# A change to a kernel

A Trainium2 kernel in raw Bass. Each change is traced through the code before it is run; then its result is given, and at the end why.

## The kernel

This version passes the check below. Parts that the changes do not touch are left out, as marked.

~~~python
from contextlib import ExitStack
import numpy as np
import concourse.bass as bass
from concourse import mybir
ALU = mybir.AluOpType
ACT = mybir.ActivationFunctionType
X = mybir.AxisListType.X
F32 = mybir.dt.float32
F16 = mybir.dt.float16
BF16 = mybir.dt.bfloat16
I32 = mybir.dt.int32
P = 128
class Stage:
    def __init__(self, sem, steps):
        self.sem, self.n, self.at = sem, len(steps), {s: i for i, s in enumerate(steps)}
    def after(self, turn, step):
        return turn * self.n + (self.at[step] + 1)
def two_layer_graph_attention(nc, x, adj, pairs, Wq, bq, Wk, bk, W_seq, a1, a2, W_out, b_out, out):
    N, D = x.shape
    E = pairs.shape[0]
    NB = N // P
    KT = D // P
    H0, H1 = 8, 16
    D0, D1 = D // H0, D // H1
    HW = D1 + 1
    ROW = H1 * HW
    HALF = ROW // 2
    SLOPE, EPS, SELF = 0.2, 1e-5, 1e-7
    LONE = float(np.exp(-SELF))
    TC = E // P
    TAIL = E - TC * P
    T = TC + 1
    CH = 8
    KE = 4
    GE = KE + 1
    GR = 3
    KW = 18 + 32
    FEW = 3
    FAR = 5.0e6
    NONE = 1.0e9
    FEWER = P // 2
    LAST = NB - 4
    SENT = 11
    AGAIN = ((0, 4), (4, 6), (6, 10), (10, 16))
    assert N * N < FAR < 2 ** 23
    with ExitStack() as ctx:
        def sb(name, shape, dt=F32):
            return ctx.enter_context(nc.sbuf_tensor(name, shape, dt))
        def sem(name):
            return ctx.enter_context(nc.semaphore(name))
        def part(buf, off, shape, dt=F32):
            n = 1
            for s in shape:
                n *= s
            words = n * (4 if dt in (F32, I32) else 2) // 4
            ap = buf[:, off:off + words]
            if dt != F32:
                ap = ap.bitcast(dt)
            names = " ".join(f"a{i}" for i in range(len(shape)))
            return ap.rearrange(f"p ({names}) -> p {names}", **{f"a{i}": s for i, s in enumerate(shape[:-1])}) \
                if len(shape) > 1 else ap
        adjbuf = sb("adjT", [P, NB * N // 2])
        arenaA = sb("arenaA", [P, NB * ROW])
# ... lines 64 to 67 left out
        ident = sb("ident", [P, P])
        identh = sb("identh", [P, P], F16)
        ones = sb("ones", [P, P])
        before = sb("before", [P, P])
# ... lines 72 to 122 left out
        a12 = sb("a12", [P, 2, D1])
        ps = ctx.enter_context(nc.psum_tensor("ps", [P, 8, 512], F32))
# ... lines 125 to 156 left out
        wtmp = part(adjbuf, 12 * 1024, [KT, H1, D1])
# ... lines 158 to 179 left out
        c_av, c_we, c_a12 = sem("c_av"), sem("c_we"), sem("c_a12")
# ... lines 181 to 207 left out
        o_load, h_turned, h_evac, z_made, z_neg, z_exp, z_used = (
            sem(n) for n in ("o_load", "h_turned", "h_evac", "z_made", "z_neg", "z_exp", "z_used"))
# ... lines 210 to 214 left out
        A_dve = Stage(sem("A_dve"), [f"hot{c}" for c in range(NCH)] + ["shift", "so", "idx", "prod", "red", "att",
                      "src", "attp", "diag", "eqs", "both", "any", "first", "keep", "code", "far", "mask", "back",
# ... lines 217 to 226 left out
        A_pool = Stage(sem("A_pool"), ["first"])
        O1_pool = Stage(sem("O1_pool"), ["first"])
        O2_pool = Stage(sem("O2_pool"), ["first"])
        O1_dve = Stage(sem("O1_dve"), ["cur", "cidx", "end"])
        O2_dve = Stage(sem("O2_dve"), ["cur", "cidx", "blank", "keep", "rec", "end"])
        owner_zero, owner_clear = sem("owner_zero"), sem("owner_clear")
        B_pool = Stage(sem("B_pool"), ["first"])
        C_pool = Stage(sem("C_pool"), ["first"])
        L_dve = Stage(sem("L_dve"), ["seqh", "Fh"] + [f"{k}{j}" for j in range(NB) for k in ("t1_", "t2_", "p_")]
                      + ["rd", "hid", "end"])
        L_pe = Stage(sem("L_pe"), [f"j{j}" for j in range(NB)])
        c_eb = sem("c_eb")
        cnt_made, cnt_summed, bad_made, bad_summed, flag_made = (
            sem(n) for n in ("cnt_made", "cnt_summed", "bad_made", "bad_summed", "flag_made"))
        span_made, keys_spread, keys_saved, edges_made = (
            sem(n) for n in ("span_made", "keys_spread", "keys_saved", "edges_made"))
        tab_store, e_arg, e_exp, e_mul, e_agg, e_rec, e_hid = (
            sem(n) for n in ("tab_store", "e_arg", "e_exp", "e_mul", "e_agg", "e_rec", "e_hid"))
        e_gather = [sem(f"e_gather{k}") for k in range(GR)]
        sp_arg = sem("sp_arg")
        e_first = [sem("e_first0"), sem("e_first1")]
        s1_split, mxe_made = sem("s1_split"), sem("mxe_made")
        self_arg, self_made, self_exp, self_kept = (sem(n) for n in ("self_arg", "self_made", "self_exp", "self_kept"))
        own_laid, e_own, hot_made, late_link = (sem(n) for n in ("own_laid", "e_own", "hot_made", "late_link"))
        e_link = sem("e_link")
        opened = sem("opened")
        e_cap, stat, z_sum = sem("e_cap"), sem("stat"), sem("z_sum")
        def every_tile(eng, body, count):
            with eng.Fori(0, T) as u:
                with eng.If(u * P < count):
                    body(u)
        def misfits(eng):
            eng.wait_ge(flag_made, 1)
            return eng.value_load(badi[0:1, 0:1], min_val=0, max_val=4 * P)
        def how_many(eng):
            eng.wait_ge(nv_made, 1)
            return eng.value_load(nvali[0:1, 0:1], min_val=0, max_val=T * P)
        def parts_of(b):
            return ((0, FEW), (FEW, GE)) if b == 0 else ((0, GE),)
        def lots_of(b):
            return tuple((k, k + 1) for k in range(GE)) if b == 0 else ((0, 2), (2, GE))
        def weighed(b, k):
            before_b = sum(len(lots_of(a)) for a in range(b))
            return before_b + 1 + [lo <= k < hi for lo, hi in lots_of(b)].index(True)
        def bank(n, width=512):
            return ps[:, n, 0:width]
        RB = ps[:, 5:8, :].rearrange("p a b -> p (a b)")[:, 0:10 * P].rearrange("p (r e) -> p r e", r=10)
        R0 = ps[:, 6:8, :].rearrange("p a (r e) -> p (a r) e", e=P)
        NW = 2 * KT
        def x_again(b):
            return x_soon[:, b, :] if b < 4 else x_late[:, b, :]
        def turn_banks(b):
            k = 2 * (b % 2)
            return ps[:, k:k + 2, :].rearrange("p a c -> p (a c)").bitcast(F16).rearrange("p (j i) -> p j i", j=NB)
        def last_half(c):
            return bank((7, 0)[c])[:, c * D // 2:(c + 1) * D // 2]
        def half_bank(n):
            return ps[:, (2, 3, 6)[n % 3], 0:D // 2 + H1]
        def sent(b):
            return 16 * ((b - SENT) // 2 + 1)
        rows_of = part(arenaA, 0, [NB, ROW])
        seq = part(arenaA, 0, [NB, H1, HW])
        hid = rows_of[:, :, 0:D]
        x1 = ax
        HC = D // 2 + H1
        Wx = part(stage, 0, [KT, 2, HC])
        xT = part(stage, 2304, [2, KT, P])
        eT = part(arenaB, 0, [2, N])
        p_raw = part(arenaB, 0, [N])
        p_buf = part(arenaB, N, [2, N])
        seqh = part(arenaB, 3 * N, [NB, D1 + 1])
# ... lines 298 to 311 left out
        s1e = part(arenaB, 0, [NB, GE * H1])
        mxe = part(arenaB, NB * GE * H1, [NB, GE * H1])
        span = part(stage, 3328, [2, KE * P], F16)
        spare = adjbuf
        G = part(spare, 6144, [GR, GE * H1, HW])
        Grow = part(spare, 6144, [GR, GE, ROW])
        ehot = part(stage, 0, [2, KE, P])
        earg = part(stage, 2 * KE * P, [3, GE * H1])
        sden = sb("sden", [P, 2, H1])
        s1 = part(scores, 0, [NB, H1])
        s2 = seq[:, :, :, D1]
        gm = sb("gm", [P, 3, H1])
        M2 = sb("M2", [P, H1])
        EF = part(arenaB, 3 * N + NB * (D1 + 1), [4, NB, H1])
# ... lines 326 to 329 left out
        hT = part(spare, 2048, [2, KT, P])
# ... lines 331 to 333 left out
        bo_at = 6144 + GR * GE * ROW
        bo = part(spare, bo_at, [D])
        sa = part(arenaB, 2 * NB * GE * H1, [4, NB, H1])
        selfp = part(arenaB, 2 * NB * GE * H1 + 4 * NB * H1, [NB, H1])
        block = ctx.enter_context(nc.Block())
        @block.sync
        def _(sp):
# ... lines 341 to 362 left out
            sp.dma_start(bq_row, bq.rearrange("(o d) -> o d", o=1).to_broadcast([P, D])).then_inc(c_b, 16)
            sp.dma_start(bk_row[:], bk.rearrange("(o d) -> o d", o=1).to_broadcast([P, D])).then_inc(c_b, 16)
            sp.dma_start(Wse, W_seq.rearrange("(b p) d -> p b d", p=P)).then_inc(c_we, 16)
            sp.dma_start(a12[:, 0, :], a1.rearrange("(o d) -> o d", o=1).to_broadcast([P, D1])).then_inc(c_a12, 16)
            sp.dma_start(a12[:, 1, :], a2.rearrange("(o d) -> o d", o=1).to_broadcast([P, D1])).then_inc(c_a12, 16)
# ... lines 368 to 390 left out
            for q, (lo, hi) in enumerate(AGAIN[1:]):
                sp.dma_start(x_late[:, lo:hi, :],
                             x[lo * P:hi * P, :].rearrange("(b p) d -> p b d", p=P)).then_inc(again[q + 1], 16)
# ... lines 394 to 407 left out
            with sp.If(misfit < 1):
                sp.dma_start(Wo, W_out.rearrange("(b p) d -> p b d", p=P)).then_inc(o_load, 16)
                sp.dma_start(bo, b_out.rearrange("(o d) -> o d", o=1).to_broadcast([P, D])).then_inc(o_load, 16)
# ... lines 411 to 414 left out
            with sp.If(0 < misfit):
# ... lines 416 to 421 left out
                sp.dma_start(eB[:, 0, :], etab[0, 0:1, :].to_broadcast([P, N])).then_inc(c_eb, 16)
                sp.dma_start(eB[:, 1, :], etab[1, 0:1, :].to_broadcast([P, N])).then_inc(c_eb, 16)
                with sp.Fori(1, H1) as h:
                    sp.wait_ge(L_dve.sem, L_dve.after(h - 1, f"t2_{NB - 1}"))
                    sp.dma_start(eB[:, 0, :], etab[0, bass.ds(h, 1), :].to_broadcast([P, N])).then_inc(c_eb, 16)
                    sp.dma_start(eB[:, 1, :], etab[1, bass.ds(h, 1), :].to_broadcast([P, N])).then_inc(c_eb, 16)
                sp.wait_ge(L_dve.sem, L_dve.n * H1)
                sp.dma_start(Wo, W_out.rearrange("(b p) d -> p b d", p=P)).then_inc(o_load, 16)
                sp.dma_start(bo, b_out.rearrange("(o d) -> o d", o=1).to_broadcast([P, D])).then_inc(o_load, 16)
# ... lines 431 to 439 left out
        def _(pool):
            g = nc.gpsimd
            g.memset(ident[:], 0.0).then_inc(masks, 1)
            g.memset(ones[:], 1.0).then_inc(masks, 1)
            g.memset(bias[:, 0:1], SELF).then_inc(masks, 1)
            g.memset(bias[:, 1:2], EPS).then_inc(masks, 1)
            g.iota(iota[:], [[1, N]], base=1, channel_multiplier=0,
                   allow_small_or_imprecise_dtypes=True).then_inc(masks, 1)
            g.iota(rowid[:], [[P, NB]], base=0, channel_multiplier=1,
                   allow_small_or_imprecise_dtypes=True).then_inc(masks, 1)
            g.iota(gid[:], [[1, 1]], base=0, channel_multiplier=1,
                   allow_small_or_imprecise_dtypes=True).then_inc(masks, 1)
            pool.wait_ge(masks, 7)
            g.affine_select(out=ident[:], in_=ident[:], compare_op=ALU.not_equal, fill=1.0, base=0,
                            pattern=[[-1, P]], channel_multiplier=1).then_inc(masks, 1)
            g.affine_select(out=before[:], in_=ones[:], compare_op=ALU.is_gt, fill=0.0, base=0,
                            pattern=[[-1, P]], channel_multiplier=1).then_inc(masks, 1)
            g.affine_select(out=below[:], in_=ones[:], compare_op=ALU.is_gt, fill=0.0, base=0,
                            pattern=[[1, P]], channel_multiplier=-1).then_inc(masks, 1)
            pool.wait_ge(masks, 10)
            g.tensor_copy(identh[:], ident[:]).then_inc(masks, 1)
            pool.wait_ge(idx_made, 1)
            for t in range(T):
                g.indirect_dma_start(out=avals[:, t:t + 1], out_offset=None, in_=adj_flat,
                                     in_offset=bass.IndirectOffsetOnAxis(ap=aidx[:, t:t + 1], axis=0)
                                     ).then_inc(c_av, 16)
            g.tensor_copy(nearer[:], before[:]).then_inc(masks, 1)
            g.memset(lower[:], 0.0).then_inc(masks, 1)
            pool.wait_ge(masks, 13)
            g.memset(nearer[FEWER:P, 0:FEWER], 0.0).then_inc(masks, 1)
            g.memset(lower[FEWER:P, :], -1.0).then_inc(masks, 1)
            pool.wait_ge(pair_step.sem, pair_step.after(0, "cur"))
            for w in range(2):
                g.indirect_dma_start(out=xso[:, w, :], out_offset=None, in_=x,
                                     in_offset=bass.IndirectOffsetOnAxis(ap=curi[:, w:w + 1], axis=0)
                                     ).then_inc(c_so, 16)
            def pass_gate(k, stage, step):
                g.tensor_tensor(gate[:, k:k + 1], ones[:, 0:1], ones[:, 1:2], ALU.mult).then_inc(stage.sem, 1)
            def loop_a(u):
                pool.wait_ge(A_dve.sem, A_dve.after(u, "idx"))
                pass_gate(0, A_pool, "first")
                for w, src in ((0, x), (1, x)):
# ... lines 482 to 484 left out
            def loop_put(u):
                pool.wait_ge(O1_dve.sem, O1_dve.after(u, "cidx"))
                pass_gate(1, O1_pool, "first")
# ... lines 488 to 490 left out
            def loop_get(u):
                pool.wait_ge(O2_dve.sem, O2_dve.after(u, "blank"))
                pass_gate(2, O2_pool, "first")
# ... lines 494 to 496 left out
            def loop_b(u):
                pool.wait_ge(B_dve.sem, B_dve.after(u, "idx"))
                pass_gate(2, B_pool, "first")
                g.indirect_dma_start(out=mg[:], out_offset=None, in_=mtab,
                                     in_offset=bass.IndirectOffsetOnAxis(ap=curi[:, 0:1], axis=0)).then_inc(b_m, 16)
            def loop_c(u):
                pool.wait_ge(C_dve.sem, C_dve.after(u, "idx"))
                pass_gate(3, C_pool, "first")
# ... lines 505 to 524 left out
            with pool.If(misfit < 1):
                pool.wait_ge(tab_store, 16 * NB)
                for b in range(NB):
                    if b % 4 == 0:
                        pool.wait_ge(edges_made, b // 4 + 1)
                    if b >= GR:
                        pool.wait_ge(e_agg, b - GR + 1)
                    for k in range(GE):
                        landed = e_first[k // FEW] if b == 0 else e_gather[b % GR]
                        source = near[:, b:b + 1] if k == 0 else eidx[:, b * KE + k - 1:b * KE + k]
                        g.indirect_dma_start(out=Grow[:, b % GR, k, :], out_offset=None, in_=seqtab,
# ... lines 536 to 538 left out
        def _(pe):
# ... lines 540 to 549 left out
            def multiply(b, lo, hi):
                if lo == 0 and b < SENT:
                    pe.wait_ge(row_evac, 2 * (b + 1))
                if lo == 0 and b >= SENT:
                    pe.wait_ge(row_sent[b % 2], sent(b))
                if lo == 0:
                    if b >= 2:
                        pe.wait_ge(ax_saved, b - 1)
                for j in range(lo, hi):
                    if b == 0:
                        pe.wait_ge(low_done, j + 1)
                    for w in range(2):
                        ins = t.matmul(bank(4 + b % 2), adjT[:, b, j, :], xsplit[:, w, j, :],
                                       start=(j == 0 and w == 0), stop=(j == NB - 1 and w == 1))
                if hi == NB:
                    ins.then_inc(ax_made, 1)
            def turn_weights():
                pe.wait_ge(c_w, 32)
                for g in range(NW):
                    if g >= 2:
                        pe.wait_ge(w_evac_a, g - 1)
                    for n in range(4):
                        ins = t.transpose(bank(6 + g % 2)[:, n * P:(n + 1) * P],
                                          Wraw[:, g // KT, n, (g % KT) * P:(g % KT + 1) * P], ident[:])
# ... lines 574 to 584 left out
            def pair_turn():
                pe.wait_ge(c_so, 32)
                for w in range(2):
                    for k in range(KT):
                        ins = t.transpose(bank(6 + w)[:, k * P:(k + 1) * P], xso[:, w, k * P:(k + 1) * P], ident[:])
                ins.then_inc(so_turned, 1)
            def pair_qk():
                for w in range(2):
                    pe.wait_ge(so_evac, w + 1)
                    for k in range(KT):
                        ins = t.matmul(bank(6 + w), xsoT[:, w, k, :], WT[:, w, k, :], start=(k == 0),
                                       stop=(k == KT - 1))
                    ins.then_inc(qk_made, 1)
            def pair_rows():
# ... lines 599 to 605 left out
                t.transpose(ps[:, 1, 0:P], Ue[:], ident[:]).then_inc(rows_made, 1)
# ... lines 607 to 653 left out
            def loop_a(u):
# ... lines 655 to 662 left out
                for w in range(2):
                    for k in range(KT):
                        ins = t.transpose(ps[:, 1 + w, k * P:(k + 1) * P], xso[:, w, k * P:(k + 1) * P], ident[:])
                ins.then_inc(M_.sem, 1)
                pe.wait_ge(S_.sem, S_.after(u, "xT1"))
                for w in range(2):
                    for k in range(KT):
                        t.matmul(bank(3 + w), xsoT[:, w, k, :], WT[:, w, k, :], start=(k == 0), stop=False)
                    ins = t.matmul(bank(3 + w), ones[0:1, :], pair_bias[w][0:1, :], start=False, stop=True)
# ... lines 672 to 689 left out
            def loop_c(u):
                pe.wait_ge(C_dve.sem, C_dve.after(u, "wx"))
                for b in range(NB):
                    if b >= 8:
                        pe.wait_ge(C_dve.sem, C_dve.after(u, f"add{b - 8}"))
                    t.matmul(bank(b % 8), wide[:, b * P:(b + 1) * P], xso[:, 0, :],
# ... lines 696 to 703 left out
            def correct(b):
                pe.wait_ge(scaled, b + 1)
                t.matmul(bank(4 + b % 2), wide0[:, b * P:(b + 1) * P], xwh[:, 1, :],
                         start=False, stop=True, skip_group_check=True).then_inc(corr_made, 1)
            def turn_x1(b):
# ... lines 709 to 711 left out
                for k in range(KT):
                    ins = t.transpose(bank(b % 2)[:, k * P:(k + 1) * P], x1[:, b, k * P:(k + 1) * P], ident[:])
                ins.then_inc(x_turned, 1)
            def make_seq(b):
                pe.wait_ge(x_evac, b + 1)
                for s in range(2):
                    n = 2 * b + s
                    if n >= 3:
                        pe.wait_ge(s12_saved, n - 2)
                    for k in range(KT):
                        ins = t.matmul(half_bank(n), xT[:, b % 2, k, :], Wx[:, k, s, :], start=(k == 0),
                                       stop=(k == KT - 1))
                    ins.then_inc(seq_made, 1)
            def spread_keys(b):
                pe.wait_ge(span_made, b + 1)
                pe.wait_ge(s1_split, b + 1)
                if b >= 1:
                    pe.wait_ge(keys_saved, b)
                for k in range(KE):
                    ins = t.matmul(ps[:, 7, k * KW:(k + 1) * KW], span[:, b % 2, k * P:(k + 1) * P], ek[:, b, :],
                                   start=True, stop=True, skip_group_check=True)
                ins.then_inc(keys_spread, 1)
            def turn_hidden(b):
                if b >= 2:
                    pe.wait_ge(h_evac, b - 1)
                for k in range(KT):
                    ins = t.transpose(bank(4 + b % 2)[:, k * P:(k + 1) * P], hid[:, b, k * P:(k + 1) * P], ident[:])
                ins.then_inc(h_turned, 1)
            def project(b):
                if b == 0:
                    pe.wait_ge(o_load, 32)
                pe.wait_ge(bias_laid, b + 1)
                pe.wait_ge(h_evac, b + 1)
                for k in range(KT):
                    ins = t.matmul(bank(6 + b % 2), hT[:, b % 2, k, :], Wo[:, k, :], start=False, stop=(k == KT - 1),
                                   skip_group_check=True)
                ins.then_inc(z_made, 1)
            def project_half(c):
                b = NB - 1
                pe.wait_ge(bias_laid, NB + c)
                pe.wait_ge(h_evac, NB)
                for k in range(KT):
                    ins = t.matmul(last_half(c), hT[:, b % 2, k, :], Wo[:, k, c * D // 2:(c + 1) * D // 2], start=False,
                                   stop=(k == KT - 1), skip_group_check=True)
                ins.then_inc(z_made, 1)
            def pe_dense():
                pe.wait_ge(exps_made, 2)
                for k in range(2):
                    if k:
                        pe.wait_ge(s1_saved, 1)
                    for b in range(NB):
                        ins = t.transpose(ps[0:H1, b // 4, (b % 4) * P:(b % 4 + 1) * P], EF[:, k, b, :], ident[:])
                    ins.then_inc(s1_turned, 1)
                pe.wait_ge(s1_saved, 2)
                with pe.Fori(0, H1) as h:
                    for j in range(NB):
                        pe.wait_ge(L_dve.sem, L_dve.after(h, f"p_{j}"))
                        for b in range(NB):
                            ins = t.matmul(ps[:, b // 8, (b % 8) * (D1 + 1):(b % 8 + 1) * (D1 + 1)],
# ... lines 771 to 773 left out
            def open_bank(k):
                t.matmul(bank(k), identh[:], iota[:, 0:512], start=True, stop=True).then_inc(opened, 1)
            def keep_busy(n):
                for _ in range(n):
                    t.matmul(bank(2), identh[:], iota[:, 0:512], start=True, stop=True)
            def pe_first_norm():
# ... lines 780 to 798 left out
                t.transpose(ps[0:H1, 6, 0:P], gm[:, 0, :], ident[:]).then_inc(g_turned, 1)
                pe.wait_ge(g_diag, 1)
                pe.wait_ge(keys_saved, NB)
                t.matmul(ps[:, 7, 0:H1], ones[0:H1, :], gm[0:H1, 1, :], start=True, stop=True).then_inc(g_all, 1)
                pe.wait_ge(s12_saved, 2 * NB)
                for k in range(4):
                    open_bank(k)
            def pe_second_layer():
                misfit = misfits(pe)
                with pe.If(misfit < 1):
                    for b in range(NB):
                        if b == 1:
                            open_bank(6)
                            open_bank(7)
                        if b >= 2:
                            pe.wait_ge(e_hid, b - 1)
                            turn_hidden(b - 2)
                        if b >= 3:
                            project(b - 3)
                        pe.wait_ge(e_own, b + 1)
                        pe.wait_ge(hot_made, b + 1)
                        for k in range(1, GE):
                            pe.wait_ge(e_mul, weighed(b, k))
                            for c in range(2):
                                ins = t.matmul(bank(2 * (b % 2) + c, HALF), ehot[:, b % 2, k - 1, :],
                                               Grow[:, b % GR, k, c * HALF:(c + 1) * HALF],
                                               start=False, stop=(k == GE - 1), skip_group_check=True)
                        ins.then_inc(e_agg, 1)
                    pe.wait_ge(e_hid, NB - 1)
                    turn_hidden(NB - 2)
                    project(NB - 3)
                    pe.wait_ge(e_hid, NB)
                    turn_hidden(NB - 1)
                    project(NB - 2)
                    for c in range(2):
                        project_half(c)
                with pe.If(0 < misfit):
                    pe_dense()
                    pe.wait_ge(L_dve.sem, L_dve.n * H1)
                    open_bank(6)
                    open_bank(7)
                    for b in range(NB):
# ... lines 841 to 857 left out
        def _(act):
# ... lines 859 to 869 left out
            def high(b):
                s.copy(xsplit[:, 0, b, :], x_in[:, b, :]).then_inc(high_done, 1)
            def save_turned(b):
                for k in range(2):
                    act.wait_ge(row_turned, 2 * b + k + 1)
                    s.copy(adjT[:, b, 8 * k:8 * k + 8, :], turn_banks(b)[:, 8 * k:8 * k + 8, :]).then_inc(row_evac, 1)
            def save_ax(b):
                act.wait_ge(ax_made, b + 1)
                s.copy(ax[:, b, :], bank(4 + b % 2)).then_inc(ax_saved, 1)
# ... lines 879 to 889 left out
            def block_step(b):
                if b + 1 < NB:
                    cast_row(b + 1)
                if b == 15:
                    act.wait_ge(rows_made, 1)
                    s.copy(Up[:], ps[:, 1, 0:P]).then_inc(u_saved, 1)
# ... lines 896 to 898 left out
                if b == 3:
                    for g in range(NW):
                        act.wait_ge(w_turned, g + 1)
                        s.copy(WT[:, g // KT, g % KT, :], bank(6 + g % 2)).then_inc(w_evac_a, 1)
                if b == 13:
                    act.wait_ge(so_turned, 1)
                    for w in range(2):
                        s.copy(xsoT[:, w].rearrange("p k e -> p (k e)"), bank(6 + w)).then_inc(so_evac, 1)
            def last_rows():
# ... lines 908 to 910 left out
                s.activation(pe8[:, 3, :], pe8[:, 2, :], ACT.Exp).then_inc(ex8_made, 1)
                s.activation(pe8[:, 4, :], pe8[:, 0, :], ACT.Exp, scale=-1.0).then_inc(ex8_made, 1)
                s.activation(pe8[:, 5, :], pe8[:, 0, :], ACT.Exp, scale=-1.0, bias=bias[:, 0:1]).then_inc(ex8_made, 1)
# ... lines 914 to 917 left out
            def loop_a(u):
                act.wait_ge(A_pe.sem, A_pe.after(u, "turn"))
                for w in range(2):
                    s.copy(xsoT[:, w].rearrange("p k e -> p (k e)"), bank(1 + w)).then_inc(A_act.sem, 1)
                act.wait_ge(A_pe.sem, A_pe.after(u, "qk"))
                s.copy(ksbm, bank(4)).then_inc(A_act.sem, 1)
            def loop_b(u):
                act.wait_ge(B_dve.sem, B_dve.after(u, "cap"))
                s.activation(attv[:, 1, :], attv[:, 0, :], ACT.Exp).then_inc(B_act.sem, 1)
            def act_many_pairs(count):
# ... lines 928 to 932 left out
                s.activation(rt[:, 1], rt[:, 0], ACT.Exp, scale=-1.0).then_inc(e_made, 1)
                s.activation(rt[:, 2], rt[:, 0], ACT.Exp, scale=-1.0, bias=bias[:, 0:1]).then_inc(e_made, 1)
                act.wait_ge(slow_wload, 16 * (KT + 1))
            def scale_x(b):
                for q, (lo, hi) in enumerate(AGAIN):
                    if b == lo:
# ... lines 939 to 941 left out
                s.activation(bank(4 + b % 2), x_again(b), ACT.Identity,
                             scale=selfw[:, 1, b:b + 1]).then_inc(scaled, 1)
# ... lines 944 to 946 left out
            def save_xT(b):
# ... lines 948 to 950 left out
                s.copy(xT[:, b % 2].rearrange("p k e -> p (k e)"), bank(b % 2)).then_inc(x_evac, 1)
            def save_seq(b):
                for k in range(2):
                    n = 2 * b + k
                    act.wait_ge(seq_made, n + 1)
                    s.copy(seq[:, b, 8 * k:8 * k + 8, 0:D1],
                           half_bank(n)[:, 0:D // 2].rearrange("p (h d) -> p h d", h=8)).then_inc(seq_saved, 1)
                    s.copy((s1, s2)[k][:, b, :], half_bank(n)[:, D // 2:D // 2 + H1]).then_inc(s12_saved, 1)
            def save_keys(b):
                act.wait_ge(keys_spread, b + 1)
                if b == 0:
                    act.wait_ge(summed, 4)
                if b % 4 == 0 and b >= 8:
                    act.wait_ge(edges_made, b // 4 - 1)
                s.copy(kbuf[:, b % 8].rearrange("p k c -> p (k c)"), ps[:, 7, 0:KE * KW]).then_inc(keys_saved, 1)
            def copy_turned(b):
                act.wait_ge(h_turned, b + 1)
                if b >= 2:
                    act.wait_ge(z_made, b - 1)
                s.copy(hT[:, b % 2].rearrange("p k e -> p (k e)"), bank(4 + b % 2)).then_inc(h_evac, 1)
            def lay_bias(b):
                if b == 0:
                    act.wait_ge(o_load, 32)
                    act.wait_ge(opened, 6)
                if b >= 2:
                    act.wait_ge(z_sum, b - 1)
                s.copy(bank(6 + b % 2), bo).then_inc(bias_laid, 1)
            def elu_part(b, measured=0):
                act.wait_ge(z_made, b + 1)
                if b >= 2:
                    act.wait_ge(z_used, b - 1)
                if measured > 0:
                    act.wait_ge(stat, 4 * measured)
                s.activation(zt[:, b % 2, :], bank(6 + b % 2), ACT.Relu, scale=-1.0).then_inc(z_neg, 1)
                act.wait_ge(z_neg, b + 1)
                s.activation(ze[:, b % 2, :], zt[:, b % 2, :], ACT.Exp, scale=-1.0).then_inc(z_exp, 1)
            def lay_half(c):
                if c == 0:
                    act.wait_ge(z_sum, NB - 2)
                else:
                    act.wait_ge(e_hid, NB - 1)
                s.copy(last_half(c), bo[:, c * D // 2:(c + 1) * D // 2]).then_inc(bias_laid, 1)
            def elu_half(c):
# ... lines 994 to 996 left out
                s.activation(zt[:, b % 2, cols], last_half(c), ACT.Relu, scale=-1.0).then_inc(z_neg, 1)
                act.wait_ge(z_neg, NB + c)
                s.activation(ze[:, b % 2, cols], zt[:, b % 2, cols], ACT.Exp, scale=-1.0).then_inc(z_exp, 1)
            def spread_of(b):
# ... lines 1001 to 1003 left out
                s.activation(mv[:, b, 0:1], stats[:, b, 0:1], ACT.Identity, scale=-1.0 / D).then_inc(stat, 1)
                s.activation(stats[:, b, 1:2], stats[:, b, 0:1], ACT.Identity, scale=-float(D) ** -1.5).then_inc(stat, 1)
                act.wait_ge(stat, 4 * b + 3)
                s.activation(zt[:, b % 2, :], x1[:, b, :], ACT.Square, bias=stats[:, b, 1:2], scale=float(D) ** -0.5,
                             accum_out=mv[:, b, 1:2]).then_inc(stat, 1)
            def last_roots(lo, hi, k):
                s.activation(rstd[:, 0, lo:hi], mv[:, lo:hi, 1], ACT.Ln, bias=bias[:, 1:2]).then_inc(log_made, 1)
                act.wait_ge(log_made, k + 1)
                s.activation(rstd[:, 1, lo:hi], rstd[:, 0, lo:hi], ACT.Exp, scale=-0.5).then_inc(last_root, 1)
            def norm_of(b):
                act.wait_ge(last_root, b // 2 + 1)
                s.activation(stats[:, b, 2:3], mv[:, b, 0:1], ACT.Identity, scale=rstd[:, 1, b:b + 1]).then_inc(shift_made, 1)
                act.wait_ge(shift_made, b + 1)
                s.activation(x1[:, b, :], x1[:, b, :], ACT.Identity, bias=stats[:, b, 2:3],
                             scale=rstd[:, 1, b:b + 1]).then_inc(fin_a, 1)
# ... lines 1019 to 1036 left out
                        save_xT(b)
                    if b >= 1:
                        save_seq(b - 1)
                    if b >= 2:
                        save_keys(b - 2)
                save_seq(NB - 1)
                save_keys(NB - 2)
                save_keys(NB - 1)
            def act_second_layer():
                misfit = misfits(act)
                with act.If(misfit < 1):
                    s.preload_act_table_set("natural_log_exp_and_others")
                    act.wait_ge(self_made, 1)
                    s.activation(sa[:, 2], sa[:, 1], ACT.Exp).then_inc(self_exp, 1)
                    for b in range(NB):
                        for lo, hi in parts_of(b):
                            n = b + 1 + (b > 0 or lo > 0)
                            a0, a2 = (earg[:, i, lo * H1:hi * H1] for i in (0, 2))
                            act.wait_ge(e_arg, n)
                            if n >= 2:
                                act.wait_ge(e_exp, n - 1)
                            s.activation(a2, a0, ACT.Relu, scale=-1.0).then_inc(e_cap, 1)
                            act.wait_ge(e_cap, n)
                            s.activation(G[:, b % GR, lo * H1:hi * H1, D1], a2, ACT.Exp, scale=-1.0).then_inc(e_exp, 1)
                        if b >= 2:
                            copy_turned(b - 2)
                        if b >= 4:
                            elu_part(b - 4, b - 5)
                        if b >= 5:
                            spread_of(b - 5)
                        if b >= 2:
                            lay_bias(b - 2)
                        if b >= 6 and b % 2 == 0:
                            act.wait_ge(stat, 4 * (b - 4))
                            last_roots(b - 6, b - 4, b // 2 - 3)
                        if b >= 7:
                            norm_of(b - 7)
                    elu_part(LAST, LAST - 1)
                    spread_of(LAST - 1)
                    copy_turned(NB - 2)
                    lay_bias(NB - 2)
                    act.wait_ge(stat, 4 * LAST)
                    last_roots(LAST - 2, LAST, LAST // 2 - 1)
                    norm_of(LAST - 3)
# ... lines 1081 to 1097 left out
                with act.If(0 < misfit):
                    act.wait_ge(args_made, 1)
                    for k in range(2):
                        s.activation(EF[:, k], z[:, k], ACT.Exp).then_inc(exps_made, 1)
                    act.wait_ge(args_made, 2)
                    s.activation(EF[:, 2], z[:, 0], ACT.Exp).then_inc(exps_made, 1)
                    s.activation(EF[:, 3], z[:, 0], ACT.Exp, scale=SLOPE).then_inc(exps_made, 1)
                    for k in range(2):
                        act.wait_ge(s1_turned, k + 1)
                        s.copy(eT[0:H1, k, :], ps[0:H1, 0:4, :].rearrange("p a b -> p (a b)")).then_inc(s1_saved, 1)
# ... lines 1108 to 1124 left out
        def _(dve):
# ... lines 1126 to 1162 left out
            def score_weights(step):
                k = step // 2
                if step % 2 == 0:
                    link(v.tensor_tensor(wtmp.rearrange("p k h d -> p (k h) d"),
                                         Wse.rearrange("p k (h d) -> p (k h) d", h=H1),
                                         a12[:, k, :].unsqueeze(1).to_broadcast([P, KT * H1, D1]), ALU.mult))
                else:
                    v.tensor_reduce(Wa[:, :, k, :], wtmp, X, ALU.add).then_inc(wa_made, 1)
            def count_pairs():
                dve.wait_ge(c_av, 16 * T)
# ... lines 1173 to 1185 left out
            def place_pairs():
# ... lines 1187 to 1191 left out
                v.tensor_tensor(ohot8.rearrange(half, h=2), c8[:, 0, :].unsqueeze(2).unsqueeze(3).to_broadcast([P, 8, 2, FEWER]),
                                iota[:, 0:FEWER].unsqueeze(1).unsqueeze(1).to_broadcast([P, 8, 2, FEWER]),
# ... lines 1194 to 1204 left out
            def attend():
                dve.wait_ge(c_b, 32)
                dve.wait_ge(qk_made, 2)
                v.tensor_tensor(prod, bank(6), pair_bias[0], ALU.add)
                link(v.tensor_tensor(ksb, bank(7), pair_bias[1], ALU.add))
# ... lines 1210 to 1217 left out
                v.tensor_tensor(diag, ident[:].unsqueeze(1).to_broadcast([P, 10, P]),
                                rowsrc[:].unsqueeze(2).to_broadcast([P, 10, P]), ALU.mult).then_inc(pair_step.sem, 1)
            def weigh_pairs():
# ... lines 1221 to 1225 left out
                v.tensor_tensor(prod8[:, 0:6], R0[:, 2:8, :], same.unsqueeze(1).to_broadcast([P, 6, P]), ALU.mult)
                link(v.tensor_tensor(prod8[:, 6:8], ps[:, 0, 0:2 * P].rearrange("p (r e) -> p r e", r=2),
                                     same.unsqueeze(1).to_broadcast([P, 2, P]), ALU.mult))
# ... lines 1229 to 1246 left out
            def share_pairs():
# ... lines 1248 to 1260 left out
                v.tensor_tensor(vsel[:], lead3[:].unsqueeze(2).to_broadcast([P, 3, NB]),
                                bsel[:].unsqueeze(1).to_broadcast([P, 3, NB]), ALU.mult).then_inc(pair_step.sem, 1)
# ... lines 1263 to 1279 left out
            def weigh_rows():
# ... lines 1281 to 1283 left out
                link(v.tensor_tensor(lone[:], lone[:], tmp[:].unsqueeze(1).to_broadcast([P, 2, NB]), ALU.mult))
# ... lines 1285 to 1324 left out
            def all_listed():
                v.tensor_scalar_add(ek[:, :, 17], rowid[:, 0:1].to_broadcast([P, NB]), 1.0)
# ... lines 1327 to 1334 left out
            def as_slot(tile):
                return tile[:].unsqueeze(1)
            def loop_a(u):
# ... lines 1338 to 1340 left out
                for c in range(NCH):
# ... lines 1342 to 1344 left out
                    v.tensor_tensor(ohot[:, c % 2, 0:n, :], pos[:, c * CH:c * CH + n].unsqueeze(2).to_broadcast([P, n, P]),
                                    iota[:, 0:P].unsqueeze(1).to_broadcast([P, n, P]), ALU.is_equal).then_inc(S.sem, 1)
# ... lines 1347 to 1353 left out
                v.tensor_tensor(prodm, bank(3), ksbm, ALU.mult).then_inc(S.sem, 1)
# ... lines 1355 to 1362 left out
                v.tensor_tensor(diagm, ident[:].unsqueeze(1).to_broadcast([P, 10, P]),
                                rowsrc[:].unsqueeze(2).to_broadcast([P, 10, P]), ALU.mult).then_inc(S.sem, 1)
# ... lines 1365 to 1373 left out
                own("first")
# ... lines 1375 to 1393 left out
                v.tensor_tensor(prod8m, RB[:, 2:10, :], same.unsqueeze(1).to_broadcast([P, H0, P]),
# ... lines 1395 to 1407 left out
                dve.wait_ge(A_pool.sem, A_pool.after(u, "first"))
                v.memset(wv[:, 3:4], 0.0).then_inc(S.sem, 1)
            def loop_put(u):
# ... lines 1411 to 1415 left out
                dve.wait_ge(O1_pool.sem, O1_pool.after(u, "first"))
                dve.wait_ge(S.sem, S.after(u, "cidx"))
                v.memset(wv[:, 3:4], 0.0).then_inc(S.sem, 1)
            def loop_get(u):
# ... lines 1420 to 1427 left out
                dve.wait_ge(O2_pool.sem, O2_pool.after(u, "first"))
# ... lines 1429 to 1435 left out
            def loop_b(u):
# ... lines 1437 to 1445 left out
                dve.wait_ge(B_pool.sem, B_pool.after(u, "first"))
# ... lines 1447 to 1461 left out
            def loop_c(u):
# ... lines 1463 to 1471 left out
                dve.wait_ge(C_pool.sem, C_pool.after(u, "first"))
# ... lines 1473 to 1480 left out
                for b in range(NB):
                    dve.wait_ge(C_pe.sem, C_pe.after(u, f"corr{b}"))
                    v.tensor_tensor(ax[:, b, :], ax[:, b, :], bank(b % 8), ALU.add).then_inc(S.sem, 1)
                own(f"add{NB - 1}")
                v.memset(wv[:, 3:4], 0.0).then_inc(S.sem, 1)
            def many_pairs(count):
# ... lines 1487 to 1513 left out
                tie(v.tensor_tensor(rt[:, 3], rt[:, 1], selfw[:, 1, :].unsqueeze(2).to_broadcast([P, NB, H0]), ALU.mult))
# ... lines 1515 to 1544 left out
            def sum_rows(b):
                dve.wait_ge(corr_made, b + 1)
                dve.wait_ge(ax_saved, b + 1)
                v.scalar_tensor_tensor(ax[:, b, :], ax[:, b, :], nbw[:, b:b + 1], bank(4 + b % 2),
# ... lines 1549 to 1570 left out
            def pick_edges(c, link):
# ... lines 1572 to 1577 left out
                link(v.tensor_tensor(pick[:, 0], kiota.unsqueeze(1).to_broadcast([P, 4 * KE, 16]),
                                     spot[:, 0].unsqueeze(2).to_broadcast([P, 4 * KE, 16]), ALU.is_equal))
# ... lines 1580 to 1603 left out
            def add_elu(b, link=None):
                dve.wait_ge(z_exp, b + 1)
                v.scalar_tensor_tensor(zt2[:, b % 2, :], bank(6 + b % 2), 0.0, ze[:, b % 2, :], ALU.max, ALU.add).then_inc(z_sum, 1)
# ... lines 1607 to 1627 left out
            v.tensor_scalar(gm[0:H1, 1, :], ident[0:H1, 0:H1], gm[0:H1, 2, 0:1], None, ALU.mult).then_inc(g_diag, 1)
# ... lines 1629 to 1633 left out
            mB = M2[:].unsqueeze(1).to_broadcast([P, NB, H1])
            def last_norm(b, roots):
                dve.wait_ge(last_root, roots)
                v.tensor_scalar(x1[:, b, :], x1[:, b, :], mv[:, b, 0:1], rstd[:, 1, b:b + 1], ALU.subtract,
                                ALU.mult).then_inc(fin_a if b < LAST else fin, 1)
            def sums(b):
                k = 2 * (b % 2)
                return ps[:, k:k + 2, 0:HALF].rearrange("p c (h e) -> p c h e", h=8)
            def heads(rows):
                return rows.rearrange("p (c h) e -> p c h e", c=2)
            def own_share(b):
                dve.wait_ge(self_kept, 1)
                dve.wait_ge(opened, 4)
                if b >= 2:
                    dve.wait_ge(e_hid, b - 1)
                v.tensor_tensor(sums(b), heads(seq[:, b]),
                                heads(selfp[:, b].unsqueeze(2)).to_broadcast([P, 2, 8, HW]), ALU.mult).then_inc(own_laid, 1)
            def add_nearest(b):
                dve.wait_ge(own_laid, b + 1)
                dve.wait_ge(e_mul, weighed(b, 0))
                v.tensor_tensor(sums(b), sums(b), heads(G[:, b % GR, 0:H1]), ALU.add).then_inc(e_own, 1)
            def finish(b):
                dve.wait_ge(e_agg, b + 1)
                v.reciprocal(sden[:, b % 2].rearrange("p (c h) -> p c h", c=2), sums(b)[:, :, :, D1]).then_inc(e_rec, 1)
                dve.wait_ge(e_rec, b + 1)
                v.tensor_tensor(heads(hid[:, b, :].rearrange("p (h d) -> p h d", h=H1)), sums(b)[:, :, :, 0:D1],
                                heads(sden[:, b % 2].unsqueeze(2)).to_broadcast([P, 2, 8, D1]), ALU.mult).then_inc(e_hid, 1)
            def self_args():
                v.tensor_tensor(sa[:, 1], s1, mB, ALU.add).then_inc(self_arg, 1)
                dve.wait_ge(self_arg, 3)
                v.scalar_tensor_tensor(sa[:, 3], sa[:, 1], SLOPE, sa[:, 1], ALU.mult, ALU.max).then_inc(self_arg, 1)
                dve.wait_ge(self_arg, 4)
                v.tensor_tensor(sa[:, 0], sa[:, 2], sa[:, 3], ALU.subtract).then_inc(self_arg, 1)
                v.tensor_tensor(mxe[:, :, 0:H1], sa[:, 3], lacks[:].unsqueeze(2).to_broadcast([P, NB, H1]),
                                ALU.add).then_inc(mxe_made, 1)
                dve.wait_ge(self_arg, 5)
                v.tensor_scalar_min(sa[:, 1], sa[:, 0], 0.0).then_inc(self_made, 1)
            def largest(c):
                rows = "p b (k h) -> p b k h"
                some = mxe[:, 4 * c:4 * c + 4, H1:].rearrange(rows, k=KE)
                v.tensor_tensor(some, s1e[:, 4 * c:4 * c + 4, H1:].rearrange(rows, k=KE),
                                M2[:].unsqueeze(1).unsqueeze(1).to_broadcast([P, 4, KE, H1]), ALU.add).then_inc(mxe_made, 1)
                dve.wait_ge(mxe_made, 2 * c + 3)
                v.scalar_tensor_tensor(some, some, SLOPE, some, ALU.mult, ALU.max).then_inc(mxe_made, 1)
            def arguments(b, lo, hi):
                first, most = (w[:, b, lo * H1:hi * H1] for w in (s1e, mxe))
                a0, a1_ = (earg[:, n, lo * H1:hi * H1] for n in range(2))
                v.tensor_tensor(a0, first, G[:, b % GR, lo * H1:hi * H1, D1], ALU.add).then_inc(sp_arg, 1)
# ... lines 1682 to 1694 left out
            def sparse():
# ... lines 1696 to 1698 left out
                largest(0)
                dve.wait_ge(self_exp, 1)
                v.tensor_tensor(selfp, sa[:, 2], deg[:, 1, :].unsqueeze(2).to_broadcast([P, NB, H1]),
                                ALU.mult).then_inc(self_kept, 1)
                dve.wait_ge(seq_made, 2 * NB)
                dve.wait_ge(x_evac, NB)
                dve.wait_ge(tab_store, 16 * NB)
                late(v.memset(seq[:, :, :, D1:HW], 1.0))
                def one_hots(b):
                    v.tensor_tensor(ehot[:, b % 2], iota[:, 0:P].unsqueeze(1).to_broadcast([P, KE, P]),
                                    erow[:, b * KE:(b + 1) * KE].unsqueeze(2).to_broadcast([P, KE, P]),
                                    ALU.is_equal).then_inc(hot_made, 1)
                def weigh(b, lo, hi):
                    dve.wait_ge(e_exp, b + 1 + (b > 0 or lo > 0))
                    for first, last in lots_of(b):
                        if not lo <= first < hi:
                            continue
                        some = G[:, b % GR, first * H1:last * H1]
                        v.tensor_tensor(some[:, :, 0:D1], some[:, :, 0:D1],
                                        some[:, :, D1:HW].to_broadcast([P, (last - first) * H1, D1]),
                                        ALU.mult).then_inc(e_mul, 1)
                        if first == 0:
                            add_nearest(b)
                own_share(0)
                one_hots(0)
                for lo, hi in parts_of(0):
                    dve.wait_ge(e_first[lo // FEW], 16 * (hi - lo))
                    arguments(0, lo, hi)
                    weigh(0, lo, hi)
                for b in range(1, NB):
                    if b == 1:
                        own_share(1)
                        one_hots(1)
                    dve.wait_ge(e_gather[b % GR], 16 * GE * (b // GR + (b % GR > 0)))
                    arguments(b, 0, GE)
                    if b >= 2:
                        own_share(b)
                        one_hots(b)
                    weigh(b, 0, GE)
                    finish(b - 1)
# ... lines 1739 to 1755 left out
            def dense():
                ties = [0]
                def tie(ins):
                    ties[0] += 1
                    ins.then_inc(e_link, 1)
                    dve.wait_ge(e_link, ties[0])
# ... lines 1762 to 1771 left out
                tie(v.memset(seqh[:, :, D1:D1 + 1], 1.0))
                with dve.Fori(0, H1) as h:
# ... lines 1774 to 1776 left out
                    v.tensor_scalar_mul(seqh[:, :, 0:D1], rows_of[:, :, bass.ds(h * HW, D1)], 1.0).then_inc(L.sem, 1)
                    v.tensor_scalar_mul(Fh.unsqueeze(3), EF[:, 2:4, :, bass.ds(h, 1)], 1.0).then_inc(L.sem, 1)
# ... lines 1779 to 1793 left out
                    O = ps[:, 0:2, 0:8 * (D1 + 1)].rearrange("p a (b d) -> p a b d", b=8)
                    v.reciprocal(rden.unsqueeze(3), O[:, :, :, D1:D1 + 1]).then_inc(L.sem, 1)
                    own("rd")
                    for a in range(2):
                        ins = v.tensor_tensor(hid[:, 8 * a:8 * a + 8, bass.ds(h * D1, D1)], O[:, a, :, 0:D1],
                                              rden[:, a, :].unsqueeze(2).to_broadcast([P, 8, D1]), ALU.mult)
                    ins.then_inc(L.sem, 1)
                    own("hid")
# ... lines 1802 to 1835 left out
~~~

## The check

Each version is built for the chip and then run in the instruction-level simulator with its race detector on. The run must end, and the outputs must be finite and agree with the reference within bounds. A version can fail by a data race, a semaphore race, a deadlock, NaN or inf, wrong values, a read of memory that it has not written, or a refusal by the build. The simulator fills memory that was never written with NaN and refuses most reads of bytes that still belong to an earlier tile.

## Change 1, to the kernel above

~~~diff
--- before.py
+++ after.py
@@ -41,6 +41,7 @@
     FEWER = P // 2
     LAST = NB - 4
     SENT = 11
+    FLIGHT = 3
     AGAIN = ((0, 4), (4, 6), (6, 10), (10, 16))
     assert N * N < FAR < 2 ** 23
     with ExitStack() as ctx:
@@ -460,6 +461,8 @@
             g.tensor_copy(identh[:], ident[:]).then_inc(masks, 1)
             pool.wait_ge(idx_made, 1)
             for t in range(T):
+                if t >= FLIGHT:
+                    pool.wait_ge(c_av, 16 * (t - FLIGHT + 1))
                 g.indirect_dma_start(out=avals[:, t:t + 1], out_offset=None, in_=adj_flat,
                                      in_offset=bass.IndirectOffsetOnAxis(ap=aidx[:, t:t + 1], axis=0)
                                      ).then_inc(c_av, 16)
~~~

### Trace

1. The diff by hunk.
   - Hunk 1 adds the Python constant `FLIGHT = 3`. It touches no buffer or semaphore.
   - Hunk 2 adds, in the Pool queue's gather loop over `t in range(T)`, `pool.wait_ge(c_av, 16 * (t - FLIGHT + 1))` for `t >= FLIGHT`. It touches semaphore `c_av`, and by ordering the gathers into `avals[:, t:t + 1]` from `adj_flat` by `aidx[:, t:t + 1]`.

2. Hunk 1, names. Is `FLIGHT` visible where it is used? It is set in the function body beside `SENT`, and the Pool function is nested there, so it is a readable closure name. The printed lines show no other use of the name.

3. Hunk 2, does the branch run at all? `T = TC + 1` with `TC = E // P`, and the value of E is not printed. `A_dve` has steps `hot{c}` for `NCH` chunks, `CH = 8` columns each. `loop_a` alternates `ohot[:, c % 2, 0:n, :]`, so more than one chunk is expected and T should exceed 8. The line that sets `NCH` is left out, so T > 3 is likely but not certain.

4. Who increments `c_av`? The printed increments are the gathers, each `.then_inc(c_av, 16)`. The printed waiters are `dve.wait_ge(c_av, 16 * T)` in `count_pairs` and now the Pool queue itself. The DVE wait asks for the full sum, which only all T gathers together can supply, so in the old text no wait looked at a partial value.

5. First trips by hand.
   - t = 0, 1, 2: three gathers are issued with no wait; up to 48 counts are outstanding.
   - t = 3: the wait asks for `c_av >= 16`.
   - t = 4: the wait asks for `c_av >= 32`, with gathers 0 to 3 issued, 64 counts possible.
   - A middle trip, t = 6: the wait asks for 64, with gathers 0 to 5 issued, 96 possible.
   - Last trip, t = T - 1: the wait asks for `16 * (T - 3)`, with T - 1 gathers issued, `16 * (T - 1)` possible.

6. Deadlock? Each wait asks for fewer counts than the already issued gathers supply: 16 of 48, 32 of 64, then 16(T-3) of 16(T-1). The gathers need `idx_made`, waited before the loop, and nothing later on the Pool queue. So every wait can be met, and `count_pairs` still gets 16 * T. No hang.

7. Which increments meet the wait at t = 3? The intent is "gather 0 has landed". Gathers 0, 1 and 2 are all in flight on the one semaphore. The Trainium skill's page on DMA says that two DMAs through one engine or queue are not ordered in completion, and nothing orders them across the 16 engines. It also says that with two in-flight DMAs on one semaphore a wait on 16·(k+1) can pass before DMA k has landed, because the later one's early increments fill the count. So 16 can be gather 1 entire, or a mix of all three. The same holds at t = 6: 64 of 96 can be any part of gathers 0 to 5 beyond what earlier waits fixed.

8. Does some other line order those increments? Between gathers 0, 1 and 2 there is no wait at all, and `idx_made` precedes all three. No line closes it. The kernel's other printed rolling waits use one semaphore per slot: `e_gather[b % GR]`, `row_sent[b % 2]`, `again[q + 1]`. The Pool loop for the sparse layer throttles on `e_agg`, a compute count, not on a DMA sum. The new wait is the printed one that asks for part of a sum from overlapping DMAs.

9. Does an early pass damage data? Each gather writes its own column `avals[:, t:t + 1]` and reads its own column of `aidx`; no slot is reused after the wait. The reader, DVE, waits for 16 * T, and only complete landing gives that. So memory and values are unaffected: no data race, stale read or wrong value follows.

10. Neighbours on the Pool queue. After the loop come `g.tensor_copy(nearer[:], before[:])`, memsets and `pool.wait_ge(masks, 13)`; they are delayed only. The operand is a plain integer wait, legal on this queue.

11. Weighing. The data are safe and nothing hangs, but from t = 3 each new wait can be met by increments of different unordered DMAs, which is a semaphore race by the check's list. It holds on every schedule provided T > 3. What could spare it is T of at most 3, or a detector that treats one queue's gathers as completing in order, which the DMA page denies. Forecast: the race detector reports a semaphore race on `c_av` at the first throttled gather.

Verdict before the run: it fails with a semaphore race (chance of passing: 15 in 100).

### Result

The version failed with a semaphore race.

~~~text
SemaphoreRace: Pool (I-328) waits for semaphore $109 c_av >= 16, which can be met by Pool (I-319) (incremented it to 16) and also by Pool (I-325) (incremented it to 48): on hardware the wait may pass after either.
~~~

## Trying a fix

Step 7 found it: I-328's wait for `c_av >= 16` is the t = 3 throttle, and I-319 (to 16) and I-325 (to 48) are likely gathers 0 and 2. A throttle must ask for every issued gather's count, as a drain every `FLIGHT` gathers does without new semaphores.

~~~diff
--- before.py
+++ after.py
@@ -462,6 +462,6 @@
             pool.wait_ge(idx_made, 1)
             for t in range(T):
-                if t >= FLIGHT:
-                    pool.wait_ge(c_av, 16 * (t - FLIGHT + 1))
+                if t > 0 and t % FLIGHT == 0:
+                    pool.wait_ge(c_av, 16 * t)
                 g.indirect_dma_start(out=avals[:, t:t + 1], out_offset=None, in_=adj_flat,
                                      in_offset=bass.IndirectOffsetOnAxis(ap=aidx[:, t:t + 1], axis=0)
~~~

At t = 3 the wait asks for 48, all that gathers 0 to 2 supply; at t = 6 for 96. Later gathers are ordered after the wait, so none can meet it, and at most `FLIGHT` are in flight. Each count is reachable, and `count_pairs` still gets `16 * T`. The remaining risk is a left-out user of `c_av` or a second fault that the first one hid; both look small. Chance of passing: 93 in 100.

The patched version passed the check.

The pass confirms that a wait for the whole issued sum, 48 at t = 3, is accepted; it was not run on a chip. That cures the fault but adds more order than needed: each third gather drains the queue, so the rolling overlap is given up. The cause's "must ask for every issued gather's count" is false: one semaphore per slot, as in `e_gather[b % GR]`, would also meet the rule below, though whether this kernel has the semaphores to spare was not checked and that was not run. Left-out uses of `c_av` were guessed harmless.

## Why change 1 failed

The deciding rule comes from the settled behaviour of counting waits: an increment that a wait does not count but that could otherwise help to meet it is safe only when it is ordered after the wait or after the increments that the wait counts. At t = 3 the later gathers in flight are neither. Before the change the printed wait on `c_av` was `dve.wait_ge(c_av, 16 * T)`, which leaves none of the printed increments uncounted.

On a chip (not run) the early pass would only loosen the throttle: each gather writes its own `avals[:, t:t + 1]`, the wait guards no reused bytes, and the printed DVE wait still asks for the whole sum.

The trace in hindsight. The forecast was right. Steps 7 and 8 decided it.

One detail in step 8 is false: "other printed rolling waits" includes `again[q + 1]`, but that name is printed only in an increment, `.then_inc(again[q + 1], 16)`; its wait is left out.

Step 3 guessed at T through `NCH`, whose line is left out; a Pool wait for 16 exists only at t = 3, so the message settles that T is at least 4. Step 4's "in the old text no wait looked at a partial value" rests on left-out lines too. The doubt in step 11 about a detector that trusts queue order is settled: it does not. The patched version passed with all gathers still on one semaphore, so sharing it was no fault in itself; asking for part of the issued sum, with nothing that orders the gathers, was.

To carry over. When a change throttles a run of DMAs by waiting for part of one semaphore's sum, check whether a DMA that the part does not count can add to it without being ordered after the wait or after the DMAs that the part counts; if so, the count does not say which of them has landed, even where no data depends on it.
